# A change to a kernel

A Trainium2 kernel in raw Bass. Each change is traced through the code before it is run; then its result is given, and at the end why.

## The inputs

From the reference program:

~~~python
kernel_name = 'mk_prb_d1_jaxref_r8_40f6f4'
~~~

The reference program's inputs, by name, type and shape:

~~~text
L0_attn_x: float32 [2, 1024, 256]
L0_attn_Wq: float32 [256, 256]
L0_attn_Wk: float32 [64, 256]
L0_attn_Wv: float32 [64, 256]
L0_attn_Wo: float32 [256, 256]
L0_ffn_router_w: float32 [256, 8]
L0_ffn_shared_gate: float32 [256, 256]
L0_ffn_shared_up: float32 [256, 256]
L0_ffn_shared_down: float32 [256, 256]
L0_ffn_w_gate: float32 [8, 256, 128]
L0_ffn_w_up: float32 [8, 256, 128]
L0_ffn_w_down: float32 [8, 128, 256]
~~~

## The kernel

This version passes the check below. Parts that the changes do not touch are left out, as marked.

~~~python
from contextlib import ExitStack
import numpy as np
import concourse.bass as bass
from concourse import mybir
ALU = mybir.AluOpType
ACT = mybir.ActivationFunctionType
AX = mybir.AxisListType
F32 = mybir.dt.float32
BF16 = mybir.dt.bfloat16
P = 128
B, S, E = 2, 1024, 256
H, KV = 32, 8
D = E // H
REP = H // KV
N = B * S
KE = E // P
BLK = 512
NBLK = N // BLK
TB = BLK // P
NT = N // P
EXP = 8
FT = 2 + EXP
EPS = 1e-5
HALF = D // 2
QPART = (0, 0, 0, 1, 2, 1)
KPART = (2, 1, 0, 0, 0, 1)
NP = len(QPART)
SR = NP * D
MR = 3
SH = 64
G = B * KV
KT = S // P
QH = S // BLK
STEPS = QH * KT
UNITS = REP * (S // P) * (S // BLK)
UPS = UNITS // STEPS
LEAD = 4
AHEAD = UNITS + LEAD * UPS
ROT = 4
LSTEPS = 2 * STEPS
TURNS = (G * STEPS - ROT) // LSTEPS
PSLOTS = 4
VW = 32
# ... lines 44 to 52 stand in the diff
    with ctx:
        def sb(name, shape, dt=F32):
            return ctx.enter_context(nc.sbuf_tensor(name, shape, dt))
        def sem(name):
            return ctx.enter_context(nc.semaphore(name))
        bank = [ctx.enter_context(nc.psum_tensor(f"bank{n}", [P, 2 * BLK], F32)) for n in range(4)]
        def pb(n):
            return bank[n // 2][:, (n % 2) * BLK:(n % 2 + 1) * BLK]
        q_stacks = nc.dram_tensor("q_stacks", (NP, G * REP * D, S), BF16).ap()
        k_stacks = nc.dram_tensor("k_stacks", (NP, G * D, S), BF16).ap()
        weights_by_expert = nc.dram_tensor("weights_by_expert", (EXP, N), F32).ap()
        max_rows = nc.dram_tensor("max_rows", (2, 2, 2, MR, S), BF16).ap()
        heads_out = nc.dram_tensor("heads_out", (G, REP, D + 1, S), F32).ap()
        res = sb("res", [P, NT, E])
        xn = sb("xn", [P, NT, E])
        xnT = sb("xnT", [P, KE, N])
# ... lines 69 to 78 stand in the diff
        mix = sb("mix", [P, EXP, FBLK])
        work = sb("work", [P, FT * FBLK + GU * 3 * FBLK])
        parts = sb("parts", [P, 2, 3, BLK], BF16)
        q1 = sb("q1", [P, 2, 2, S], BF16)
        k1 = sb("k1", [P, 2, S], BF16)
        q2 = sb("q2", [P, 2, 2, S], BF16)
        k2 = sb("k2", [P, 2, S], BF16)
# ... lines 86 to 95 left out
        comb = sb("comb", [P, EXP, NT])
        combT = sb("combT", [P, P])
        unit_max = sb("unit_max", [P, 2, UNITS])
        neg_max = sb("neg_max", [P, 2, UNITS // 2])
        neg_maxT = sb("neg_maxT", [REP * KT, P])
        neg_rest = sb("neg_rest", [REP * KT, P])
# ... lines 102 to 108 stand in the diff
        rope_a = [probs[:, n, 0:BLK] for n in range(2)]
        rope_b = [probs[:, n, BLK:2 * BLK] for n in range(2)]
        x_in = [sem(f"x_in{q}") for q in range(NBLK)]
        tables_in, w_qk_in, w_gu_in, w_dn_in = sem("tables_in"), sem("w_qk_in"), sem("w_gu_in"), sem("w_dn_in")
        w_o_in, w_vr_in = sem("w_o_in"), sem("w_vr_in")
        ident_in, tables_k_in, before_in = sem("ident_in"), sem("tables_k_in"), sem("before_in")
        filled = sem("filled")
# ... lines 116 to 118 left out
        qk_ready, qk_read, rope_sum = sem("qk_ready"), sem("qk_read"), sem("rope_sum")
        part1, rest1, part2, part3 = sem("part1"), sem("rest1"), sem("part2"), sem("part3")
        stacked = [sem(f"stacked{n}") for n in range(2)]
        vr_ready, vr_read = sem("vr_ready"), sem("vr_read")
# ... lines 123 to 126 left out
        gu_ready, gu_kept, gu_read, hid_steps, down_done, res_done = (
            sem("gu_ready"), sem("gu_kept"), sem("gu_read"), sem("hid_steps"), sem("down_done"), sem("res_done"))
        qk1_in = [sem(f"qk1_in{n}") for n in range(2)]
        qk2_in = [sem(f"qk2_in{n}") for n in range(2)]
        m_ready, m_done, neg_ready = sem("m_ready"), sem("m_done"), sem("neg_ready")
        s_ready, s_done = sem("s_ready"), sem("s_done")
        rest_done, parts_ready, rows_stored = sem("rest_done"), sem("parts_ready"), sem("rows_stored")
        rows_in = [sem(f"rows_in{n}") for n in range(2)]
        v_ready, pv_done, pv_read = sem("v_ready"), sem("pv_done"), sem("pv_read")
        heads_free = [sem(f"heads_free{n}") for n in range(2)]
        attn_in = [sem(f"attn_in{c}") for c in range(5)]
        den_done, attn_done, o_ready, o_done, out_sent = (
# ... lines 139 to 166 stand in the diff
            return 0 if g == 0 else entries(STEPS * g - LEAD) + 2
        def pair_entry(n):
            return entries(n // 2) + n % 2
        def unit_of(u):
            return u // 4 % KT, u // 2 % 2, u // 32 * 2 + u % 2
# ... lines 172 to 182 stand in the diff
            for t in range(ROT):
                one(t, 0)
            with eng.Fori(0, TURNS) as i:
                for t in range(ROT, ROT + LSTEPS):
# ... lines 187 to 194 stand in the diff
                    does[what](n)
        block = ctx.enter_context(nc.Block())
        @block.sync
        def _(sp):
            xv = x.rearrange("(t p) e -> p t e", p=P)
            at = P + EXP * EXP
            def load_x(q):
                sp.dma_start(res[:, q * TB:(q + 1) * TB, :], xv[:, q * TB:(q + 1) * TB, :]).then_inc(x_in[q], 16)
            load_x(0)
            sp.dma_start(w_qk[:, :, :, :], wqkv).then_inc(w_qk_in, 16)
# ... lines 205 to 209 left out
            sp.wait_ge(x_in[3], 16)
            sp.dma_start(w_gu[:, :, :, :, :], wgu).then_inc(w_gu_in, 16)
            sp.dma_start(w_dn[:, :, :], wdn).then_inc(w_dn_in, 16)
            sp.dma_start(w_o[:, :, :], wo).then_inc(w_o_in, 16)
            def store_parts(r):
                kind, a, q = ROPE[r]
                sp.wait_ge(part3, r + 1)
                for part in range(3):
                    js = [j for j in range(NP) if (QPART if kind == "q" else KPART)[j] == part]
                    js = slice(js[0], js[-1] + 1, js[1] - js[0] if len(js) > 1 else 1)
                    for half in range(1 if kind == "q" else 2):
# ... lines 221 to 229 left out
                        sp.dma_start(to.rearrange("j f s -> f j s"), src.unsqueeze(1).to_broadcast((rows, n, BLK))
                                     ).then_inc(stacked[r % 2], 16)
            def load_mix(blk):
                sp.dma_start(mix[:, :, :], weights_by_expert[:, bass.ds(blk * FBLK, FBLK)].unsqueeze(0).to_broadcast(
                    (P, EXP, FBLK))).then_inc(mix_in, 16)
            def comb_out(_):
                sp.wait_ge(comb_kept, 1)
# ... lines 237 to 251 stand in the diff
                    sp.dma_start(max_rows[n, h // 2, h % 2].rearrange("m (t p) -> t m p", p=P),
                                 neg_parts[h * KT:(h + 1) * KT, :, :]).then_inc(rows_stored, 16)
                sp.wait_ge(rows_stored, 16 * REP * (g + 1) + 32 * REP * i)
                for h in range(2):
                    sp.dma_start(q2[SH * h + SR:SH * h + SR + MR, n, :, :],
                                 max_rows[n, :, h].rearrange("a m s -> m a s")).then_inc(rows_in[n], 16)
            def send_heads(k, g_dyn, i):
                sp.wait_ge(pv_read, k + 1 + 4 * i)
                for j in range(REP):
                    sp.dma_start(heads_out.rearrange("g r d s -> (g r) d s")[
                        bass.ds(g_dyn * REP + j, 1), :, (k % 2) * BLK:(k % 2 + 1) * BLK].rearrange("o d s -> (o d) s"),
                        heads[32 * j:32 * j + D + 1, k % 2, :]).then_inc(heads_free[k % 2], 16)
            def load_heads(c):
                g0, g1, half = PIECES[c]
                for n in range(2):
                    if half is None or half == n:
                        sp.wait_ge(heads_free[n], 16 * REP * (g1 + 1))
                for k0 in range(g0, g1, KV // KE):
                    k1_ = min(g1, k0 + KV // KE)
                    a, b, rows, at = piece_place(k0, k1_, half)
                    src = heads_out.rearrange("g r d s -> (g r) d s")[k0 * REP:k1_ * REP, :, at]
                    to = slice(b * S + at.start, b * S + at.stop)
# ... lines 274 to 296 stand in the diff
                    if g + 1 < G:
                        sp.wait_ge(s_ready, entries(g * STEPS) + (2 * LSTEPS + 2) * i)
                        load_stacks(q2, k2, gd + 1, (g + 1) % 2, qk2_in[(g + 1) % 2])
                    if g + 2 < G:
                        sp.wait_ge(m_ready, UNITS * (g + 1) + 2 * UNITS * i)
                        load_stacks(q1, k1, gd + 2, g % 2, qk1_in[g % 2])
                if s == 11:
# ... lines 304 to 326 stand in the diff
            pool.memset(k2[:, :, :], 1.0).then_inc(filled, 1)
            pool.memset(v_now[:, :, :, :], 1.0).then_inc(filled, 1)
            pool.memset(zeros[:, :], 0.0).then_inc(filled, 1)
            def rope_add(r):
                pool.wait_ge(qk_read, 2 * (r + 1))
                pool.tensor_tensor(rope_a[r % 2], rope_a[r % 2], rope_b[r % 2], ALU.add).then_inc(rope_sum, 1)
            def third_part(r):
                pool.wait_ge(part2, r + 1)
# ... lines 335 to 341 stand in the diff
                pool.tensor_tensor(th, th, gate, ALU.mult).then_inc(hid_steps, 1)
# ... lines 343 to 350 stand in the diff
                        pool.wait_ge(mix_in, 16 * (blk + 1) + 16 * i)
                    pool.wait_ge(hid_steps, done + 3 + grow)
                    pool.tensor_tensor(hid[:, m, :], hid[:, m, :], mix[:, m - 2, :], ALU.mult).then_inc(hid_steps, 1)
            def values(g, n):
                v = v_all[:, :, :, :, :].rearrange("p b k t d -> p (b k) t d")[:, bass.ds(g, 1), :, :].rearrange(
                    "p o t d -> p (o t) d")
                pool.tensor_tensor(v_now[:, n, :, 0:D], v,
                                   zeros[:, 0:KT * D].rearrange("p (t d) -> p t d", t=KT), ALU.add).then_inc(v_ready, 1)
            def split_maxima(g, i):
                ent = turn_entry(g) + 1
                pool.wait_ge(s_done, ent + (2 * LSTEPS + 2) * i)
                if g > 0:
                    pool.wait_ge(rows_stored, 16 * REP * g + 32 * REP * i)
                pool.tensor_tensor(neg_parts[:, 0, :], neg_maxT[:, :], zeros[0:REP * KT, :], ALU.add
                                   ).then_inc(rest_done, 1)
                pool.wait_ge(rest_done, 3 * g + 1 + 6 * i)
                pool.tensor_tensor(neg_parts[:, 1, :], neg_maxT[:, :], neg_parts[:, 0, :], ALU.subtract
                                   ).then_inc(rest_done, 1)
                pool.tensor_tensor(neg_rest[:, :], neg_maxT[:, :], neg_parts[:, 0, :], ALU.subtract
                                   ).then_inc(rest_done, 1)
# ... lines 371 to 384 stand in the diff
                    if g >= 1:
                        pool.wait_ge(pv_done, STEPS * g + LSTEPS * i)
# ... lines 387 to 394 stand in the diff
            at = P + EXP * EXP
            act.dma_start(ident[:, :], tables[:, 0:P]).then_inc(ident_in, 16)
            act.dma_start(cos_sin[:, :, :], tables[:, at:at + 2 * S].rearrange("p (c s) -> p c s", c=2)
                          ).then_inc(tables_in, 16)
            act.dma_start(w_vr[:, :, :], wvr).then_inc(w_vr_in, 16)
            act.dma_start(before[:, :], tables[:, P:P + EXP * EXP]).then_inc(before_in, 16)
            def root(q):
# ... lines 402 to 404 left out
            def keep_turned(q):
                act.wait_ge(turned, 2 * q + 1)
                act.activation(xnT[:, 0, q * BLK:(q + 1) * BLK], pb(4), ACT.Copy).then_inc(turned_a, 1)
            def first_part(r):
                act.wait_ge(rope_sum, r + 1)
                if r >= 2:
                    act.wait_ge(stacked[r % 2], stored(r - 2))
                act.activation(parts[:, r % 2, 0, :], rope_a[r % 2], ACT.Copy).then_inc(part1, 1)
            def second_part(r):
                act.wait_ge(rest1, r + 1)
                act.activation(parts[:, r % 2, 1, :], rope_b[r % 2], ACT.Copy).then_inc(part2, 1)
            def keep_vr(q):
                act.wait_ge(vr_ready, q + 1)
                vr = pb(6)[:, 0:TB * (KV * D + EXP)].rearrange("p (t c) -> p t c", t=TB)
                b, t0 = q // QH, (q % QH) * TB
                act.activation(v_all[:, b, :, t0:t0 + TB, :].rearrange("p k t d -> p t k d"),
                               vr[:, :, 0:KV * D].rearrange("p t (k d) -> p t k d", k=KV), ACT.Copy
                               ).then_inc(vr_read, 1)
                act.activation(logits[:, q * TB:(q + 1) * TB, :], vr[:, :, KV * D:], ACT.Copy).then_inc(vr_read, 1)
            def router_exp(_):
                act.wait_ge(top_max, 1)
                act.activation(rt[:, 1, :, :], rt[:, 0, :, :], ACT.Exp).then_inc(top_exp, 1)
            def keep_comb(_):
                act.wait_ge(comb_turned, 1)
                act.activation(combT[:, :], pb(6)[:, 0:P], ACT.Copy).then_inc(comb_kept, 1)
# ... lines 430 to 454 stand in the diff
                act.activation(heads[:, k % 2, :], pb(6), ACT.Copy).then_inc(pv_read, 1)
            def one(t, i):
                g, s = t // STEPS, t % STEPS
                for n in (2 * t, 2 * t + 1):
                    act.wait_ge(s_ready, pair_entry(n) + 1 + (2 * LSTEPS + 2) * i)
                    if n % 2 == 0 and n >= PSLOTS:
# ... lines 461 to 468 stand in the diff
                    turned_maxima(g + 1, i)
            act.wait_ge(part3, ROPES)
            steps(act, one)
            keep_heads(2 * G - 1, 0)
        @block.vector
        def _(dve):
# ... lines 475 to 479 left out
            def norm(q):
                sl = slice(q * TB, (q + 1) * TB)
                dve.wait_ge(x_in[q], 16)
                for t in range(q * TB, (q + 1) * TB):
                    last = nc.vector.bn_stats(stats[:, t, :], res[:, t, :])
                link(last)
                for t in range(q * TB, (q + 1) * TB):
                    last = nc.vector.bn_aggr(mv[:, t, :], stats[:, t, :])
                link(last)
                nc.vector.tensor_scalar(ln[:, 0, sl], mv[:, sl, 1], EPS, None, ALU.add).then_inc(var_ready, 1)
# ... lines 490 to 498 left out
            def keep_turned(q):
# ... lines 500 to 518 left out
            def router(_):
                dve.wait_ge(vr_read, 2 * NBLK)
# ... lines 521 to 534 left out
                link(nc.vector.tensor_tensor(
                    rank[:, 1], rank[:, 1],
                    before[:, :].rearrange("p (o e j) -> p o e j", o=1, e=EXP).to_broadcast((P, NT, EXP, EXP)), ALU.mult))
                link(nc.vector.tensor_tensor(rank[:, 0], rank[:, 0], rank[:, 1], ALU.add))
                link(nc.vector.tensor_reduce(rt[:, 1, :, :], rank[:, 0], AX.X, ALU.add))
# ... lines 540 to 546 stand in the diff
                g, u = m // UNITS, m % UNITS
                qt, kh, h = unit_of(u)
                if u == 0 and g >= 2:
                    dve.wait_ge(neg_ready, g - 1 + 2 * i)
                dve.wait_ge(m_ready, m + 1 + 2 * UNITS * i)
                col = (h * KT + qt) * 2 + kh
                nc.vector.tensor_reduce(unit_max[:, g % 2, col:col + 1], pb(m_bank(m)), AX.X, ALU.max
                                        ).then_inc(m_done, 1)
                if u == UNITS - 1:
                    dve.wait_ge(m_done, m + 1 + 2 * UNITS * i)
                    if g >= 1:
                        dve.wait_ge(s_ready, turn_entry(g - 1) + 1 + (2 * LSTEPS + 2) * i)
                    nc.vector.tensor_reduce(neg_max[:, g % 2, :],
                                            unit_max[:, g % 2, :].rearrange("p (c k) -> p c k", k=2), AX.X, ALU.max,
                                            negate=True).then_inc(neg_ready, 1)
# ... lines 562 to 589 stand in the diff
            def turn(q):
                pe.wait_ge(xn_ready, TB * (q + 1))
                if q >= 1:
                    pe.wait_ge(turned_a, q)
                    pe.wait_ge(turned_d, q)
                for k in range(KE):
                    for t in range(TB):
                        last = nc.tensor.transpose(pb(4 + k)[:, t * P:(t + 1) * P],
                                                   xn[:, q * TB + t, k * P:(k + 1) * P], ident[:, :])
                    last.then_inc(turned, 1)
            def project(r):
# ... lines 601 to 606 left out
                if r >= 2:
                    pe.wait_ge(qk_read, 2 * (r - 1))
                for rot in range(2):
                    to = pb(2 * (r % 2) + rot)
                    for k in range(KE):
                        if kind == "q":
                            last = nc.tensor.matmul(to, w_qk[:, k, rot, a * P:(a + 1) * P],
                                                    xnT[:, k, q * BLK:(q + 1) * BLK], start=(k == 0), stop=(k == KE - 1))
                        else:
                            for half in range(2):
                                tok = a * S + half * BLK
                                last = nc.tensor.matmul(to[half * SH:(half + 1) * SH, :],
# ... lines 619 to 621 left out
            def values_router(q):
# ... lines 623 to 626 left out
                if q >= 1:
                    pe.wait_ge(vr_read, 2 * q)
                C = KV * D + EXP
                for t in range(TB):
                    for k in range(KE):
                        last = nc.tensor.matmul(pb(6)[:, t * C:(t + 1) * C],
                                                xnT[:, k, q * BLK + t * P:q * BLK + (t + 1) * P],
                                                w_vr[:, k, :], start=(k == 0), stop=(k == KE - 1))
                last.then_inc(vr_ready, 1)
            def turn_comb(_):
                pe.wait_ge(comb_ready, 1)
                pe.wait_ge(vr_read, 2 * NBLK)
                nc.tensor.transpose(pb(6)[:, 0:P], comb[:, :, :].rearrange("p e t -> p (e t)"), ident[:, :]
                                    ).then_inc(comb_turned, 1)
            def feed_forward(blk, j, i):
# ... lines 642 to 651 stand in the diff
                                          xnT[:, k, bass.ds((blk + i) * FBLK, FBLK)], start=(k == 0), stop=(k == KE - 1))
                    if j % UP_MM == UP_MM - 1:
                        mm.then_inc(gu_ready, 1)
# ... lines 655 to 665 stand in the diff
                        mm.then_inc(down_done, 1)
            def unit(m, i):
                g, u = m // UNITS, m % UNITS
# ... lines 669 to 675 stand in the diff
                    pe.wait_ge(turned_a, NBLK)
                    pe.wait_ge(turned_d, NBLK)
                rows = slice(SH * (h % 2), SH * (h % 2) + SH)
                nc.tensor.matmul(pb(m_bank(m)), q1[rows, n, h // 2, qt * P:(qt + 1) * P],
                                 k1[rows, n, kh * BLK:(kh + 1) * BLK], start=True, stop=True).then_inc(m_ready, 1)
            def turn_maxima(g, i):
                ent = turn_entry(g)
                pe.wait_ge(neg_ready, g + 1 + 2 * i)
                if ent >= 2:
                    pe.wait_ge(s_done, ent - 1 + (2 * LSTEPS + 2) * i)
                nc.tensor.transpose(s_slot(ent)[0:REP * KT, 0:P], neg_max[:, g % 2, :], ident[:, :]).then_inc(s_ready, 1)
            def scores(n, i):
# ... lines 688 to 690 left out
                if e >= 2:
                    pe.wait_ge(s_done, e - 1 + (2 * LSTEPS + 2) * i)
                for h in range(2):
                    rows = slice(SH * h, SH * h + SH)
                    last = nc.tensor.matmul(s_slot(e)[:, h * BLK:(h + 1) * BLK], k2[rows, g % 2, kt * P:(kt + 1) * P],
                                            q2[rows, g % 2, n % 2, qh * BLK:(qh + 1) * BLK], start=True, stop=True)
                last.then_inc(s_ready, 1)
            def weigh_values(t, i):
                g, kt, k = t // STEPS, t % KT, t // KT
                if kt == 0 and k >= 1:
                    pe.wait_ge(pv_read, k + 4 * i)
                if t % STEPS == 0:
                    pe.wait_ge(v_ready, g + 1 + 2 * i)
                pe.wait_ge(s_done, pair_entry(2 * t + 1) + 1 + (2 * LSTEPS + 2) * i)
                for h in range(REP):
                    n = 2 * t + h // 2
                    last = nc.tensor.matmul(pb(6)[32 * h:32 * h + 32, :], v_now[:, g % 2, kt, :],
# ... lines 708 to 722 stand in the diff
                for n in range(2):
                    for m in range(AHEAD + UPS * t + 2 * n, AHEAD + UPS * t + 2 * n + 2):
                        if m < G * UNITS:
# ... lines 726 to 762 stand in the diff
    sg, su, eg, eu = a(L0_ffn_shared_gate), a(L0_ffn_shared_up), a(L0_ffn_w_gate), a(L0_ffn_w_up)
    gate = np.concatenate([sg, eg.transpose(1, 0, 2).reshape(E, -1)], 1).reshape(E, FT, P)
    up = np.concatenate([su, eu.transpose(1, 0, 2).reshape(E, -1)], 1).reshape(E, FT, P)
    wgu = np.stack([gate, up], 2).reshape(KE, P, FT, 2, P).transpose(1, 0, 2, 3, 4)
    wdn = np.concatenate([a(L0_ffn_shared_down).reshape(2, P, E), a(L0_ffn_w_down)]).transpose(1, 0, 2)
# ... lines 768 to 779 stand in the diff
    nc = bacc.Bacc("TRN2", target_bir_lowering=False, num_devices=1)
    aps = {k: nc.dram_tensor(k, v.shape, mybir.dt.from_np(v.dtype), kind="ExternalInput").ap()
           for k, v in arrays.items()}
# ... lines 783 to 786 left out
~~~

## The check

Each version is built for the chip and then run in the instruction-level simulator with its race detector on. The run must end, and the outputs must be finite and agree with the reference within bounds. A version can fail by a data race, a semaphore race, a deadlock, NaN or inf, wrong values, a read of memory that it has not written, or a refusal by the build. The simulator fills memory that was never written with NaN and refuses most reads of bytes that still belong to an earlier tile.

## Change 1, to the kernel above

~~~diff
--- before.py
+++ after.py
@@ -44,9 +44,10 @@
 SCALE = 1.0 / float(np.sqrt(D))
 FBLK = N // (TURNS + 1)
 FTB = FBLK // P
-SLOTS = 2 * LSTEPS
 UP_MM = 2 * KE
-DOWN_AT = SLOTS - FT * FTB
+DOWN_AT = UP_MM * FT + 2
+SLOTS = DOWN_AT + FT * FTB
+LAST = G * STEPS - ROT - TURNS * LSTEPS
 GU = 3
 def ffn_attention_block(nc, x, wqkv, wo, wgu, wdn, wvr, tables, out):
     ctx = ExitStack()
@@ -69,10 +70,8 @@
         w_gu = sb("w_gu", [P, KE, FT, 2, P])
         w_dn = sb("w_dn", [P, FT, E])
         w_o = sb("w_o", [P, KE, E])
-        w_qk = sb("w_qk", [P, KE, 2, 2 * P + SH])
         w_vr = sb("w_vr", [P, KE, KV * D + EXP])
-        cos_sin = sb("cos_sin", [P, 2, S])
-        cos_sin_k = sb("cos_sin_k", [P, 2, BLK])
+        early = sb("early", [P, 2 * S + 2 * BLK + KE * 2 * (2 * P + SH)])
         ident = sb("ident", [P, P])
         zeros = sb("zeros", [P, P])
         before = sb("before", [P, EXP * EXP])
@@ -102,7 +101,10 @@
         neg_parts = sb("neg_parts", [REP * KT, MR, P], BF16)
         hid = work[:, 0:FT * FBLK].rearrange("p (m n) -> p m n", m=FT)
         gu = work[:, FT * FBLK:].rearrange("p (o w n) -> p o w n", o=GU, w=3)
-        attnT = work[:, 0:KE * N].rearrange("p (a n) -> p a n", a=KE)
+        cos_sin = early[:, 0:2 * S].rearrange("p (c s) -> p c s", c=2)
+        cos_sin_k = early[:, 2 * S:2 * S + 2 * BLK].rearrange("p (c s) -> p c s", c=2)
+        w_qk = early[:, 2 * S + 2 * BLK:].rearrange("p (k r f) -> p k r f", k=KE, r=2)
+        attnT = early[:, 0:KE * N].rearrange("p (a n) -> p a n", a=KE)
         xflat = xn[:, :, :].rearrange("p t e -> p (t e)")
         denT = xflat.rearrange("p (a n) -> p a n", a=KE)
         rank = xflat[:, 0:2 * NT * EXP * EXP].rearrange("p (w t e j) -> p w t e j", w=2, t=NT, e=EXP)
@@ -139,28 +141,46 @@
             sem("den_done"), sem("attn_done"), sem("o_ready"), sem("o_done"), sem("out_sent"))
         ROPE = []
         for b in range(B):
-            ROPE += [("q", a, QH * b + q) for q in range(QH) for a in range(KE)] + [("k", b, None)]
+            ROPE += [("q", 0, QH * b), ("k", b, None), ("q", 0, QH * b + 1), ("q", 1, QH * b), ("q", 1, QH * b + 1)]
         ROPES = len(ROPE)
         def stored(r):
             return sum(16 * 3 * (1 if ROPE[j][0] == "q" else 2) for j in range(r % 2, r + 1, 2))
+        def ffn_place(t):
+            if ROT <= t < ROT + TURNS * LSTEPS:
+                p = (t - ROT) % LSTEPS
+                return p, range(2 * p, min(2 * p + 2, SLOTS))
+            p = t - ROT - TURNS * LSTEPS
+            if p < 0:
+                return None, ()
+            if p <= DOWN_AT // 2 - 1:
+                return p, range(2 * p, 2 * p + 2)
+            lo = DOWN_AT + 3 * (p - DOWN_AT // 2)
+            return p, range(min(lo, SLOTS), min(lo + 3, SLOTS))
+        def ffn_blk(t):
+            return 0 if t < ROT + TURNS * LSTEPS else TURNS
+        def tiles_up(t):
+            return [j // UP_MM for j in ffn_place(t)[1] if j < UP_MM * FT and j % UP_MM == UP_MM - 1]
+        def steps_before(t, n):
+            p = ffn_place(t)[0]
+            return t - n if p is not None and p >= n else 0
         def hid_count(m):
             return 3 * m + max(m - 2, 0)
         HID = hid_count(FT)
         AHEAD_ORDER = [
-            ("norm", 0), ("turn", 0), ("norm", 1), ("rope", 0), ("turn", 1), ("rope", 1), ("vr", 0), ("rest", 0),
-            ("norm", 2), ("rope", 2), ("rest", 1), ("rope", 3), ("turn", 2), ("rest", 2), ("vr", 1), ("rope", 4),
-            ("rest", 3), ("norm", 3), ("rest", 4), ("loads", 0), ("turn", 3), ("vr", 2), ("vr", 3), ("rope", 5),
-            ("rope", 6), ("rest", 5), ("router", 0), ("rest", 6)]
-        more = [("rope", 7), ("rope", 8), ("rest", 7), ("rope", 9), ("rest", 8), ("rest", 9), ("comb", 0)]
-        slot = 0
-        for p in range(AHEAD // 2):
-            AHEAD_ORDER += [("m", 2 * p), ("m", 2 * p + 1)]
-            if more:
-                AHEAD_ORDER.append(more.pop(0))
-            elif slot < SLOTS:
-                AHEAD_ORDER += [("f", slot), ("f", slot + 1)]
-                slot += 2
-        AHEAD_ORDER += [("f", j) for j in range(slot, SLOTS)]
+            ("norm", 0), ("turn", 0), ("norm", 1), ("turn", 1), ("project", 0), ("rope", 0), ("project", 1), ("rest", 0),
+            ("rope", 1), ("project", 2), ("rest", 1), ("norm", 2), ("rope", 2), ("rest", 2), ("project", 3), ("turn", 2),
+            ("loads", 0), ("norm", 3), ("rope", 3), ("rest", 3), ("turn", 3), ("vr", 0), ("vr", 1), ("vr", 2), ("vr", 3),
+            ("project", 4), ("project", 5), ("router", 0), ("rope", 4), ("rest", 4), ("loads", 1)]
+        more = [x for r in range(5, ROPES) for x in (
+            [("project", r + 1)] * (r + 1 < ROPES) + [("rope", r), ("m", 2), ("rest", r), ("m", 2)])] + [("comb", 0)]
+        m = 0
+        for what, n in more:
+            if what == "m":
+                AHEAD_ORDER += [("m", m), ("m", m + 1)]
+                m += 2
+            else:
+                AHEAD_ORDER.append((what, n))
+        AHEAD_ORDER += [("m", n) for n in range(m, UNITS)] + [("maxima", 0)] + [("m", n) for n in range(UNITS, AHEAD)]
         def entries(t):
             return 1 + 2 * t + min((t + LEAD - 1) // STEPS, G - 1)
         def turn_entry(g):
@@ -172,11 +192,15 @@
         def m_bank(m):
             return 4 + m % 2
         PIECES = [(0, KV, None), (KV, KV + 4, None), (KV + 4, G - 1, None), (G - 1, G, 0), (G - 1, G, 1)]
-        PIECE_STEPS = [G * STEPS - 20, G * STEPS - 19, G * STEPS - 12, G * STEPS - 4]
+        LOAD_STEPS = [G * STEPS - 26, G * STEPS - 25, G * STEPS - 12, G * STEPS - 4]
+        DIVIDE_STEPS = [G * STEPS - 19, G * STEPS - 17, G * STEPS - 7]
+        PROJECT_STEP = G * STEPS - 16
         def piece_place(g0, g1, half):
             b, k = g0 // KV, g0 % KV
             rows = slice(k % 4 * REP * D, (k % 4 + g1 - g0) * REP * D)
             return k // 4, b, rows, slice(0, S) if half is None else slice(half * BLK, (half + 1) * BLK)
+        def out_bank(t):
+            return pb(4 + t % 2 if t < NT // B else t - NT // B)
         def s_slot(e):
             return bank[e % 2]
         def steps(eng, one):
@@ -187,8 +211,6 @@
                     one(t, i)
             for t in range(ROT + TURNS * LSTEPS, G * STEPS):
                 one(t, 0)
-        def place(t):
-            return (t - ROT) % LSTEPS if ROT <= t < ROT + TURNS * LSTEPS else None
         def ahead(**does):
             for what, n in AHEAD_ORDER:
                 if what in does:
@@ -237,15 +259,13 @@
                 sp.dma_start(weights_by_expert.rearrange("e (t p) -> (e t) p", p=P), combT[:, :]
                              ).then_inc(comb_stored, 16)
                 sp.wait_ge(comb_stored, 16)
-                load_mix(0)
             def load_stacks(q_to, k_to, g, n, landed):
-                for h in range(REP):
-                    at = SH * (h % 2)
-                    sp.dma_start(q_to[at:at + SR, n, h // 2, :], q_stacks[:, bass.ds(g * REP * D + h * D, D), :]
-                                 ).then_inc(landed, 16)
                 for h in range(2):
-                    sp.dma_start(k_to[SH * h:SH * h + SR, n, :], k_stacks[:, bass.ds(g * D, D), :]
-                                 ).then_inc(landed, 16)
+                    at = SH * h
+                    sp.dma_start(q_to[at:at + SR, n, :, :].rearrange("r a s -> r (a s)"),
+                                 q_stacks[:, bass.ds(g * REP * D + h * 2 * D, 2 * D), :].rearrange(
+                                     "j (d a) s -> j d (a s)", a=2)).then_inc(landed, 16)
+                    sp.dma_start(k_to[at:at + SR, n, :], k_stacks[:, bass.ds(g * D, D), :]).then_inc(landed, 16)
             def maxima_rows(g, n, i):
                 sp.wait_ge(parts_ready, g + 1 + 2 * i)
                 for h in range(REP):
@@ -274,23 +294,31 @@
                     sp.dma_start(attnT[rows, a, to], src[:, 0:D, :]).then_inc(attn_in[c], 16)
                     sp.dma_start(denT[rows, a, to], src[:, D:D + 1, :].to_broadcast(
                         ((k1_ - k0) * REP, D, at.stop - at.start))).then_inc(attn_in[c], 16)
-            def first_loads(_):
-                for r in (3, 4):
+            def send_out(q):
+                sp.wait_ge(o_done, TB * (q + 1))
+                sp.dma_start(out.rearrange("(t p) e -> p t e", p=P)[:, q * TB:(q + 1) * TB, :],
+                             res[:, q * TB:(q + 1) * TB, :]).then_inc(out_sent, 16)
+            def first_loads(n):
+                if n == 0:
+                    for r in (1, 2):
+                        sp.wait_ge(stacked[r % 2], stored(r))
+                    sp.wait_ge(filled, 4)
+                    load_stacks(q1, k1, 0, 0, qk1_in[0])
+                else:
+                    load_stacks(q1, k1, 1, 1, qk1_in[1])
+                    load_stacks(q2, k2, 0, 0, qk2_in[0])
+            def first_maxima(_):
+                for r in (ROPES - 2, ROPES - 1):
                     sp.wait_ge(stacked[r % 2], stored(r))
-                sp.wait_ge(filled, 4)
-                load_stacks(q1, k1, 0, 0, qk1_in[0])
-                load_stacks(q1, k1, 1, 1, qk1_in[1])
-                load_stacks(q2, k2, 0, 0, qk2_in[0])
-            ahead(rest=store_parts, comb=comb_out, loads=first_loads)
-            for r in (ROPES - 2, ROPES - 1):
-                sp.wait_ge(stacked[r % 2], stored(r))
-            maxima_rows(0, 0, 0)
+                maxima_rows(0, 0, 0)
+            ahead(rest=store_parts, comb=comb_out, loads=first_loads, maxima=first_maxima)
             def one(t, i):
                 g, s = t // STEPS, t % STEPS
                 gd = g + 2 * i
-                if place(t) == 1:
-                    sp.wait_ge(hid_steps, HID + HID * i)
-                    load_mix(i + 1)
+                if ffn_place(t)[0] == 0:
+                    blk = ffn_blk(t)
+                    sp.wait_ge(hid_steps, 1 + HID * blk + HID * i)
+                    load_mix(blk + i)
                 if s == 1 and g >= 1:
                     send_heads(2 * g - 1, gd - 1, i)
                 if s == 4:
@@ -304,23 +332,24 @@
                     send_heads(2 * g, gd, i)
                 if s == 15 and g + 1 < G:
                     maxima_rows(g + 1, (g + 1) % 2, i)
-                for c, at in enumerate(PIECE_STEPS):
+                for c, at in enumerate(LOAD_STEPS):
                     if t == at:
-                        if c == 0:
-                            sp.wait_ge(res_done, TURNS + 1)
                         load_heads(c)
+                if t == G * STEPS - 2:
+                    send_out(0)
+                    send_out(1)
             steps(sp, one)
             send_heads(2 * G - 1, G - 1, 0)
             load_heads(4)
-            ov = out.rearrange("(t p) e -> p t e", p=P)
-            for q in range(NBLK):
-                sp.wait_ge(o_done, TB * (q + 1))
-                sp.dma_start(ov[:, q * TB:(q + 1) * TB, :], res[:, q * TB:(q + 1) * TB, :]).then_inc(out_sent, 16)
+            send_out(2)
+            send_out(3)
             sp.wait_ge(out_sent, 16 * NBLK)
         @block.gpsimd
         def _(pool):
             for n in range(2):
                 pool.sem_inc(heads_free[n], 16 * REP)
+            for done in (hid_steps, down_done, res_done):
+                pool.sem_inc(done, 1)
             pool.memset(q1[:, :, :, :], 0.0).then_inc(filled, 1)
             pool.memset(q2[:, :, :, :], 0.0).then_inc(filled, 1)
             pool.memset(k1[:, :, :], 1.0).then_inc(filled, 1)
@@ -335,7 +364,7 @@
                 pool.tensor_tensor(parts[:, r % 2, 2, :], rope_b[r % 2], parts[:, r % 2, 1, :], ALU.subtract
                                    ).then_inc(part3, 1)
             def hidden(blk, m, i):
-                done, grow = HID * blk + hid_count(m), HID * i
+                done, grow = 1 + HID * blk + hid_count(m), HID * i
                 o = m % GU
                 th, gate, up = gu[:, o, 0, :], gu[:, o, 1, :], gu[:, o, 2, :]
                 pool.wait_ge(gu_kept, 2 * (FT * blk + m + 1) + 2 * FT * i)
@@ -343,8 +372,8 @@
                 pool.wait_ge(hid_steps, done + 1 + grow)
                 pool.tensor_tensor(th, th, gate, ALU.add).then_inc(hid_steps, 1)
                 pool.wait_ge(hid_steps, done + 2 + grow)
-                if m == 0 and blk >= 1:
-                    pool.wait_ge(down_done, blk + i)
+                if m == 0:
+                    pool.wait_ge(down_done, 1 + blk + i)
                 pool.tensor_tensor(hid[:, m, :], th, up, ALU.mult).then_inc(hid_steps, 1)
                 if m >= 2:
                     if m == 2:
@@ -371,14 +400,12 @@
                 pool.wait_ge(rest_done, 3 * g + 3 + 6 * i)
                 pool.tensor_tensor(neg_parts[:, 2, :], neg_rest[:, :], neg_parts[:, 1, :], ALU.subtract
                                    ).then_inc(parts_ready, 1)
-            def hidden_ahead(j):
-                if j % UP_MM == UP_MM - 1 and j < UP_MM * FT:
-                    hidden(0, j // UP_MM, 0)
-            ahead(rope=rope_add, rest=third_part, f=hidden_ahead)
-            pool.wait_ge(vr_read, 2 * NBLK)
-            pool.wait_ge(filled, 6)
-            values(0, 0)
-            split_maxima(0, 0)
+            def first_split(_):
+                pool.wait_ge(vr_read, 2 * NBLK)
+                pool.wait_ge(filled, 6)
+                values(0, 0)
+                split_maxima(0, 0)
+            ahead(rope=rope_add, rest=third_part, maxima=first_split)
             def one(t, i):
                 g, s = t // STEPS, t % STEPS
                 if s == 3 and g + 1 < G:
@@ -387,8 +414,8 @@
                     values(g + 1 + 2 * i, (g + 1) % 2)
                 if s == STEPS - LEAD + 1 and g + 1 < G:
                     split_maxima(g + 1, i)
-                if place(t) is not None and place(t) % 2 and 3 <= place(t) <= 2 * FT + 1:
-                    hidden(1, (place(t) - 3) // 2, i)
+                for m in tiles_up(steps_before(t, 2)):
+                    hidden(ffn_blk(t), m, i)
             steps(pool, one)
         @block.scalar
         def _(act):
@@ -430,25 +457,18 @@
             def keep_gu(blk, m, i):
                 o = m % GU
                 act.wait_ge(gu_ready, FT * blk + m + 1 + FT * i)
-                if m >= GU:
-                    act.wait_ge(hid_steps, HID * blk + hid_count(m - GU + 1) + HID * i)
-                elif blk >= 1:
-                    act.wait_ge(hid_steps, HID * blk + HID * i)
+                act.wait_ge(hid_steps, 1 + HID * blk + (hid_count(m - GU + 1) if m >= GU else 0) + HID * i)
                 act.activation(gu[:, o, 0, :], pb(7)[:, 0:FBLK], ACT.Tanh, scale=0.5).then_inc(gu_kept, 1)
                 act.activation(gu[:, o, 1:3, :], pb(7).rearrange("p (w n) -> p w n", w=2), ACT.Copy, scale=0.5
                                ).then_inc(gu_kept, 1)
-            def gu_ahead(j):
-                if j % UP_MM == UP_MM - 1 and j < UP_MM * FT:
-                    keep_gu(0, j // UP_MM, 0)
-            ahead(norm=root, turn=keep_turned, rope=first_part, rest=second_part, vr=keep_vr, router=router_exp,
-                  comb=keep_comb, f=gu_ahead)
             def turned_maxima(g, i):
                 ent = turn_entry(g)
                 act.wait_ge(s_ready, ent + 1 + (2 * LSTEPS + 2) * i)
                 if g > 0:
                     act.wait_ge(parts_ready, g + 2 * i)
                 act.activation(neg_maxT[:, :], s_slot(ent)[0:REP * KT, 0:P], ACT.Copy).then_inc(s_done, 1)
-            turned_maxima(0, 0)
+            ahead(norm=root, turn=keep_turned, rope=first_part, rest=second_part, vr=keep_vr, router=router_exp,
+                  comb=keep_comb, maxima=lambda _: turned_maxima(0, 0))
             def keep_heads(k, i):
                 act.wait_ge(pv_done, KT * (k + 1) + LSTEPS * i)
                 act.wait_ge(heads_free[k % 2], 16 * REP * (k // 2 + 1) + 32 * REP * i)
@@ -461,8 +481,9 @@
                         act.wait_ge(pv_done, (n - PSLOTS) // 2 + 1 + LSTEPS * i)
                     act.activation(probs[:, n % PSLOTS, :], s_slot(pair_entry(n))[:, :], ACT.Exp, scale=SCALE
                                    ).then_inc(s_done, 1)
-                    if n % 2 == 0 and place(t) is not None and place(t) % 2 == 0 and 2 <= place(t) <= 2 * FT:
-                        keep_gu(1, (place(t) - 2) // 2, i)
+                    if n % 2 == 0:
+                        for m in tiles_up(steps_before(t, 1)):
+                            keep_gu(ffn_blk(t), m, i)
                     if n % 2 == 1 and t >= KT and t % KT == 0:
                         keep_heads(t // KT - 1, i)
                 if s == STEPS - LEAD and g + 1 < G:
@@ -540,7 +561,7 @@
                 nc.vector.scalar_tensor_tensor(comb[:, :, :].rearrange("p e t -> p t e"), rt[:, 1, :, :], 2.0,
                                                rt[:, 0, :, :], ALU.is_lt, ALU.mult).then_inc(comb_ready, 1)
             def add_down(i):
-                dve.wait_ge(down_done, i + 1)
+                dve.wait_ge(down_done, i + 2)
                 r = res[:, bass.ds(i * FTB, FTB), :].rearrange("p t e -> p (t e)")
                 nc.vector.scalar_tensor_tensor(r, pb(7), 2.0, r, ALU.mult, ALU.add).then_inc(res_done, 1)
             def unit(m, i):
@@ -562,28 +583,39 @@
             ahead(norm=norm, turn=keep_turned, rope=rope_products, rest=first_rest, router=router,
                   m=lambda m: unit(m, 0))
             def one(t, i):
-                if place(t) == 0:
-                    add_down(i)
-                elif t == ROT + TURNS * LSTEPS:
-                    add_down(TURNS)
                 for m in range(AHEAD + UPS * t, AHEAD + UPS * (t + 1)):
                     if m < G * UNITS:
                         unit(m, i)
-            steps(dve, one)
-            divided = 0
-            for c, (g0, g1, half) in enumerate(PIECES):
+                p = ffn_place(t)[0]
+                if p is not None and t < ROT + TURNS * LSTEPS and p == LSTEPS - 1:
+                    add_down(i)
+                if t == G * STEPS - 1:
+                    add_down(TURNS)
+                for c, at in enumerate(DIVIDE_STEPS):
+                    if t == at:
+                        divide(c)
+                if PROJECT_STEP < t <= PROJECT_STEP + NT // B:
+                    add_attention(t - PROJECT_STEP - 1)
+            def divide(c):
+                g0, g1, half = PIECES[c]
                 places = [piece_place(k0, min(g1, k0 + 4), half) for k0 in range(g0, g1, 4)]
                 dve.wait_ge(attn_in[c], 32 * len(places))
                 for a, b, rows, at in places:
                     to = slice(b * S + at.start, b * S + at.stop)
                     nc.vector.reciprocal(denT[rows, a, to], denT[rows, a, to]).then_inc(den_done, 1)
-                    divided += 1
-                    dve.wait_ge(den_done, divided)
+                    divided[0] += 1
+                    dve.wait_ge(den_done, divided[0])
                     nc.vector.tensor_tensor(attnT[rows, a, to], attnT[rows, a, to], denT[rows, a, to], ALU.mult
                                             ).then_inc(attn_done, 1)
-            for t in range(NT):
+            def add_attention(t):
                 dve.wait_ge(o_ready, t + 1)
-                nc.vector.tensor_tensor(res[:, t, :], pb(t % 8)[:, 0:E], res[:, t, :], ALU.add).then_inc(o_done, 1)
+                nc.vector.tensor_tensor(res[:, t, :], out_bank(t)[:, 0:E], res[:, t, :], ALU.add).then_inc(o_done, 1)
+            divided = [0]
+            steps(dve, one)
+            divide(3)
+            divide(4)
+            for t in range(NT // B, NT):
+                add_attention(t)
         @block.tensor
         def _(pe):
             pe.wait_ge(ident_in, 16)
@@ -642,10 +674,7 @@
                 if j < UP_MM * FT:
                     m, w, k = j // UP_MM, j % UP_MM // KE, j % KE
                     if m == 0 and j == 0:
-                        if blk == 0:
-                            pe.wait_ge(w_gu_in, 16)
-                        else:
-                            pe.wait_ge(res_done, blk + i)
+                        pe.wait_ge(res_done, 1 + blk + i)
                     elif j % UP_MM == 0:
                         pe.wait_ge(gu_kept, 2 * (FT * blk + m) + 2 * FT * i)
                     mm = nc.tensor.matmul(pb(7)[:, w * FBLK:(w + 1) * FBLK], w_gu[:, k, m, w, :],
@@ -655,11 +684,9 @@
                 elif j >= DOWN_AT:
                     tt, m = (j - DOWN_AT) // FT, (j - DOWN_AT) % FT
                     if j == DOWN_AT:
-                        if blk == 0:
-                            pe.wait_ge(w_dn_in, 16)
                         pe.wait_ge(gu_kept, 2 * FT * (blk + 1) + 2 * FT * i)
                     if tt == 0:
-                        pe.wait_ge(hid_steps, HID * blk + hid_count(m + 1) + HID * i)
+                        pe.wait_ge(hid_steps, 1 + HID * blk + hid_count(m + 1) + HID * i)
                     mm = nc.tensor.matmul(pb(7)[:, tt * E:(tt + 1) * E], hid[:, m, tt * P:(tt + 1) * P],
                                           w_dn[:, m, :], start=(m == 0), stop=(m == FT - 1))
                     if j == SLOTS - 1:
@@ -669,7 +696,7 @@
                 qt, kh, h = unit_of(u)
                 n = g % 2
                 if u == 0:
-                    pe.wait_ge(qk1_in[n], 96 * (g // 2 + 1) + 96 * i)
+                    pe.wait_ge(qk1_in[n], 64 * (g // 2 + 1) + 64 * i)
                 if m >= 2:
                     pe.wait_ge(m_done, m - 1 + 2 * UNITS * i)
                 else:
@@ -708,15 +735,23 @@
                                             probs[:, n % PSLOTS, (h % 2) * BLK:(h % 2 + 1) * BLK],
                                             start=(kt == 0), stop=(kt == KT - 1))
                 last.then_inc(pv_done, 1)
-            ahead(turn=turn, rope=project, vr=values_router, comb=turn_comb, m=lambda m: unit(m, 0),
-                  f=lambda j: feed_forward(0, j, 0))
-            pe.wait_ge(qk_read, 2 * ROPES)
+            def first_maxima(_):
+                pe.wait_ge(qk_read, 2 * ROPES)
+                turn_maxima(0, 0)
+            def project_out(t):
+                for a in range(KE):
+                    last = nc.tensor.matmul(out_bank(t)[:, 0:E], attnT[:, a, t * P:(t + 1) * P], w_o[:, a, :],
+                                            start=(a == 0), stop=(a == KE - 1))
+                last.then_inc(o_ready, 1)
+            ahead(turn=turn, project=project, vr=values_router, comb=turn_comb, m=lambda m: unit(m, 0),
+                  maxima=first_maxima)
             pe.wait_ge(comb_kept, 1)
-            turn_maxima(0, 0)
+            pe.wait_ge(w_gu_in, 16)
+            pe.wait_ge(w_dn_in, 16)
             def one(t, i):
                 g, s = t // STEPS, t % STEPS
                 if s == 0:
-                    pe.wait_ge(qk2_in[g % 2], 96 * (g // 2 + 1) + 96 * i)
+                    pe.wait_ge(qk2_in[g % 2], 64 * (g // 2 + 1) + 64 * i)
                     pe.wait_ge(rows_in[g % 2], 32 * (g // 2 + 1) + 32 * i)
                 scores(2 * t, i)
                 scores(2 * t + 1, i)
@@ -726,37 +761,41 @@
                             unit(m, i)
                     if n == 0 and t >= 1:
                         weigh_values(t - 1, i)
-                    if place(t) is not None:
-                        feed_forward(1, 2 * place(t) + n, i)
+                    for j in ffn_place(t)[1][n:1 + 2 * n]:
+                        feed_forward(ffn_blk(t), j, i)
                 if s == STEPS - LEAD and g + 1 < G:
                     turn_maxima(g + 1, i)
+                if PROJECT_STEP <= t < PROJECT_STEP + NT // B:
+                    o = t - PROJECT_STEP
+                    if o == 0:
+                        pe.wait_ge(w_o_in, 16)
+                        pe.wait_ge(attn_done, 2)
+                        pe.wait_ge(res_done, TURNS + 1)
+                        pe.wait_ge(m_done, G * UNITS)
+                    if o >= 2:
+                        pe.wait_ge(o_done, o - 1)
+                    project_out(o)
             steps(pe, one)
             weigh_values(G * STEPS - 1, 0)
-            pe.wait_ge(w_o_in, 16)
-            for t in range(NT):
-                if t == 0:
-                    pe.wait_ge(pv_read, 2 * G)
-                    pe.wait_ge(m_done, G * UNITS)
-                    pe.wait_ge(s_done, entries(G * STEPS))
-                    pe.wait_ge(res_done, TURNS + 1)
-                if t >= 8:
-                    pe.wait_ge(o_done, t - 7)
+            pe.wait_ge(pv_read, 2 * G)
+            pe.wait_ge(o_done, NT // B)
+            pe.wait_ge(s_done, entries(G * STEPS))
+            pe.wait_ge(res_done, TURNS + 2)
+            for t in range(NT // B, NT):
                 if t % TB == 0:
-                    pe.wait_ge(attn_done, (2, 2, 5, 6)[t // TB])
-                for a in range(KE):
-                    last = nc.tensor.matmul(pb(t % 8)[:, 0:E], attnT[:, a, t * P:(t + 1) * P], w_o[:, a, :],
-                                            start=(a == 0), stop=(a == KE - 1))
-                last.then_inc(o_ready, 1)
+                    pe.wait_ge(attn_done, 5 if t == NT // B else 6)
+                project_out(t)
 def kernel(L0_attn_x, L0_attn_Wq, L0_attn_Wk, L0_attn_Wv, L0_attn_Wo, L0_ffn_router_w, L0_ffn_shared_gate,
            L0_ffn_shared_up, L0_ffn_shared_down, L0_ffn_w_gate, L0_ffn_w_up, L0_ffn_w_down):
     import concourse.bacc as bacc
     from concourse.bass_utils import run_bass_kernel_spmd
     def a(v):
         return np.asarray(v)
+    order = np.arange(E).reshape(KV, 2, 2, D).transpose(0, 2, 3, 1).reshape(-1)
     swap = np.arange(E).reshape(-1, 2, HALF)[:, ::-1].reshape(-1)
     wq, wk, wv = a(L0_attn_Wq), a(L0_attn_Wk), a(L0_attn_Wv)
-    plain = np.concatenate([wq, wk])
-    other = np.concatenate([wq[swap], wk[swap[:KV * D]]])
+    plain = np.concatenate([wq[order], wk])
+    other = np.concatenate([wq[swap[order]], wk[swap[:KV * D]]])
     wqkv = np.stack([plain.T, other.T], 1).reshape(KE, P, 2, -1).transpose(1, 0, 2, 3)
     wvr = np.concatenate([wv.T, a(L0_ffn_router_w)], 1).reshape(KE, P, -1).transpose(1, 0, 2)
     wo = a(L0_attn_Wo).T.reshape(KE, P, E).transpose(1, 0, 2)
@@ -768,12 +807,12 @@
     f = np.float32
     inv = (f(1.0) / np.power(f(10000.0), np.arange(0, D, 2, dtype=f) / f(D))).astype(f)
     angle = np.outer(np.arange(S, dtype=f), inv).astype(f)
-    cos = np.cos(angle).T[np.arange(P) % HALF]
-    sin = np.sin(angle).T[np.arange(P) % HALF]
-    sign = np.where(np.arange(P) % D < HALF, f(-1), f(1))[:, None]
+    def rotation(dim):
+        sign = np.where(dim < HALF, f(-1), f(1))[:, None]
+        return np.cos(angle).T[dim % HALF], np.sin(angle).T[dim % HALF] * sign
     before = np.broadcast_to(np.tril(np.ones((EXP, EXP), f), -1).reshape(1, -1), (P, EXP * EXP))
-    stack = [np.concatenate([v[:SH, :BLK], v[:SH, BLK:]]) for v in (cos, sin * sign)]
-    tables = np.concatenate([np.eye(P, dtype=f), before, cos, sin * sign, *stack], 1).astype(f)
+    stack = [np.concatenate([v[:SH, :BLK], v[:SH, BLK:]]) for v in rotation(np.arange(P) % D)]
+    tables = np.concatenate([np.eye(P, dtype=f), before, *rotation(order[:P] % D), *stack], 1).astype(f)
     arrays = {"x": a(L0_attn_x).reshape(N, E), "wqkv": wqkv, "wo": wo, "wgu": wgu, "wdn": wdn, "wvr": wvr,
               "tables": tables}
     arrays = {k: np.ascontiguousarray(v) for k, v in arrays.items()}
~~~

### Trace

1. Diff inventory.
- Constants: DOWN_AT=4·10+2=42, SLOTS=42+20=62, with FBLK=256, FTB=2, FT=10, TURNS=7, STEPS=16, LSTEPS=32.
- `early` replaces `w_qk`, `cos_sin` and `cos_sin_k`; `attnT` moves there from `work`.
- ROPE order, `ffn_place`, `tiles_up`, `steps_before` and AHEAD_ORDER are new, as are LOAD/DIVIDE/PROJECT steps and `out_bank`.
- SP: merged stack loads, two-part `first_loads`, `first_maxima`, mix loading, early `send_out`.
- Pool: three `sem_inc`, offset counts in `hidden`, `first_split`.
- ACT: `keep_gu` counts. DVE: `add_down` at turn end, `divide` and `add_attention` inside the steps.
- PE: waits 96 become 64, `project_out`, `first_maxima`, moved weight waits.
- Host: `order`, `rotation`.

2. Space and views. Removed: 2·2·320+2·1024+2·512=4352 floats. `early` = 2048+1024+1280=4352, so nothing grows. `attnT` takes 2·2048=4096, in bounds. The views split as 2×1024, 2×512 and 2×2×320. `attnT` no longer touches `work`, which explains the dropped `res_done` wait before the first load.

3. Can `attnT` overwrite tables still in use? The first write is SP at t=230, after `sp.wait_ge(heads_free[n], 16 * REP * (g1 + 1))`, 576. Those heads come from PE work issued after `pe.wait_ge(qk_read, 2 * ROPES)`, so every rope product and projection precedes it. `denT` over `xn` rests on the same chain plus `comb_kept`, which follows the router's `rank` use.

4. Host permutation. `order` puts head 2·hi+lo, dim d at row kv·32+lo·16+2d+hi. The load takes 16 rows from g·32+16h and views "j (d a) s -> j d (a s)"; row 2d+a is hi=a. It lands at partition 64·lo+8j+d, slot hi: the place the old h%2, h//2 gave. The a stride is S and s has step 1, so the merge is legal. `swap[order]` gives each row its rotation partner, and `order[:P] % D` gives matching cosine and sign; the second 128 rows repeat the pattern. K keeps plain order and plain tables. Values agree.

5. Stack semaphores. A load issues 2·2=4 DMAs, 64 counts. Each parity loads once per two groups: 64·(g//2+1)+64i. Group 0 needs ropes 0, 2 (q) and 1 (k); `for r in (1, 2)` waits stacked[1]≥96 and stacked[0]≥48+48=96. Rope 3 is stored only after `("loads", 0)` in SP order, so it cannot fill that count. Group 1 lies in the same a=0 rows. Later groups follow the waits for ropes 8 and 9. `filled` ≥4 covers q1, q2, k1, k2.

6. Ahead order, possible cycle? PE: turn 0, 1, project 0–3, turn 2, 3, vr 0–3, project 4, 5. Project 5 waits `qk_read` 8, meaning rope 3, which DVE runs before keep_turned 3 and router. Project 6 waits 10, rope 4, already ahead on DVE. Afterwards each round is project r+1 (except the last, r=9), rope r, two units, rest r, two units; 5·4=20 units, then comb, 20..63, maxima, 64..79. DVE reaches unit 63 without a maxima transpose, so `neg_ready` 1 arrives. Unit 64 waits qk1_in[1] ≥64, supplied by loads 1. Does the k rope at r=1 have its xnT inputs and k tables? Turns 0 and 1 precede project 1; the detailed waits in project and rope_products are left out, so nothing is concluded from them.

7. Transitions at maxima. PE transposes into bank[0] after all rope reads; ACT's copy waits s_ready 1; Pool waits s_done 1; SP waits parts_ready 1. The order is consistent, and `turned_maxima` is now defined before `ahead` uses it.

8. FFN turn 0 by hand. At p=0 (t=4), SP waits hid_steps ≥1 from the added increment and loads mix 0. PE waits res_done ≥1. Tile 0 ends at j=3, p=1; ACT keeps it at p=2 after hid_steps ≥1; Pool runs hidden at p=3 with down_done ≥1 and leaves hid_steps at 4. Tile 9 ends at p=19, is kept at 20 and is hidden at 21, leaving 1+38=39. Down starts at j=42, p=21, waiting gu_kept 20; m=9 at p=25 waits 39. Slot 61 is p=30, down_done 2. DVE at p=31 waits i+2=2, making res_done 2; turn 1 waits 1+1. A middle turn i=3 starts at hid_steps 115, res_done 4. The gu ring holds three: m=3 waits hid_count(1), tile 0. Slots 40 and 41 issue nothing.

9. Could the added increments be mistaken for completions? For PE's wait on `res_done`, ACT's first wait on `hid_steps` and Pool's wait on `down_done`, the wait of 1 precedes the first real increment by dependency. Waiting for 2 needs both the setup increment and the matmul's. The counts stay unambiguous.

10. Last block, blk=7, t=228..255. p=0..20 gives slots 0..41; p=21 gives 42..44; p=27 gives 60,61. The slice `[n:1 + 2 * n]` takes one then up to two. SP waits 1+38·7=267 before mix 7; pool waits mix_in 128. PE's final down makes down_done 9, and DVE at 255 waits TURNS+2=9, giving res_done 9. PE asks for 9 only after the steps.

11. Early output projection. DVE's last unit is 1023 at t=235. SP loads pieces 0 and 1 at 230 and 231; DVE divides at 237 and 239. Batch 0 needs attn_done 2, both column halves. PE at 240 waits attn_done 2, res_done 8 (1+7 loop blocks) and m_done 1024, so banks 4 and 5 are free. For o≥2, `pe.wait_ge(o_done, o - 1)` frees tile o−2's bank. DVE adds at 241..248; res tiles 0..7 were finished before res_done 8, carried through o_ready. Does DVE's block at 237 starve SP? SP's t=230 load depends on groups 0..7, long finished.

12. Later pieces. Piece 2 loads at 244, after group 14's second half is sent at 241; DVE divides at 249. Piece 3 is loaded at 252, and DVE takes it after add_down. attn_done totals: 2, 3, 4, 5, 6. Tiles 8..11 wait 5, tiles 12..15 wait 6, matching their halves.

13. Tail banks. Tiles 8..15 use pb(0)..pb(7) once each. s_done frees 0–3, o_done ≥8 frees 4–5, pv_read 32 frees 6, res_done 9 frees 7. The Trainium skill's PSUM page says two engines on one bank and quadrant at once collide; each reader here is waited for. `send_out(0)` and `(1)` at t=254 wait o_done 4 and 8, and touch tiles 0..7 while add_down(7) touches 14 and 15.

14. Weighing. No printed line fails. The riskiest new access is PE writing banks 4 and 5 while the steps still run, closed by `pe.wait_ge(m_done, G * UNITS)` and the o_done waits. Residual doubt lies in omitted waits for reordered ropes. The forecast is a pass.

Verdict before the run: it passes the check (chance of passing: 83 in 100).

### Result

The version passed the check.

## Why change 1 passed

A near version deadlocked:

~~~text
DeadlockException: Deadlock detected!
simulate(): machine quiescent with 54 timeline(s) still parked — deadlock:
  core 0 I-1425: parked on SemWait { wait: SyncWait { sync_type: semaphore, id: 152, ant_name: Some("s_ready"), wait_mode: sem_ge_imm, wait_value: Some(476), wait_reg: None }, receive_overhead_ns: 4 }
  core 0 I-2572: parked on SemWait { wait: SyncWait { sync_type: semaphore, id: 149, ant_name: Some("m_ready"), wait_mode: sem_ge_imm, wait_value: Some(1001), wait_reg: None }, receive_overhead_ns: 7 }
[cut]
~~~

From that version to this one:

~~~diff
--- before.py
+++ after.py
@@ -153,7 +153,8 @@
             if p < 0:
                 return None, ()
-            first = (SLOTS - 2 * (LAST - 2))
-            lo = 3 * min(p, first) + 2 * max(p - first, 0)
-            return p, range(min(lo, SLOTS), min(lo + (3 if p < first else 2), SLOTS))
+            if p <= DOWN_AT // 2 - 1:
+                return p, range(2 * p, 2 * p + 2)
+            lo = DOWN_AT + 3 * (p - DOWN_AT // 2)
+            return p, range(min(lo, SLOTS), min(lo + 3, SLOTS))
         def ffn_blk(t):
             return 0 if t < ROT + TURNS * LSTEPS else TURNS
~~~

The place most likely to break was the last feed-forward block, where 62 slots must fit into 28 steps. PE's `pe.wait_ge(gu_kept, 2 * (FT * blk + m) + 2 * FT * i)` needs the previous tile kept. ACT keeps it one step later (`tiles_up(steps_before(t, 1))`), behind an `ACT.Exp` that needs that later step's scores.

`if p <= DOWN_AT // 2 - 1:` returns slots 2p and 2p+1, so tile m ends at p=2m+1 and the next starts at p=2m+2, after PE has issued that step's scores. Three slots per step begin only at p=21, where the slots are down matmuls. Slot 51 (m=9) falls at p=24, while Pool's `hidden` for tile 9 is at p=21.

The near version had `first`=62−2·26=10 and gave three slots per step from p=0. At p=1 (t=229), slot 3 ends tile 0 and slot 4 waits for it to be kept in the same step. ACT at t=230 waits `s_ready` 475+1=476. DVE at t=230 waits for unit 80+4·230=1000, `m_ready` 1001. Both values match the message; PE as the blocked party is read from the code, since the printed lines do not include its wait. The rule is a wait cycle between in-order queues, from the code and the message.

On a chip. No chip run of this version is shown, and a pass in the simulator leaves that open.

The trace in hindsight. The forecast was right. Steps 8 and 10 decided it: step 8 has tile 0 ending at p=1 and kept at p=2, and step 10 gives "p=0..20 gives slots 0..41" with three slots only from 42. The recounts agree: 4352 floats, 64 per load, `hid_steps` 267, slots 60 and 61 at p=27, `attn_done` 2 to 6. Step 10 never asks whether three up slots per step would close a cycle, and step 14 names banks 4 and 5 as the riskiest place, not this spacing. Step 6 left the detailed waits of the k rope open because their lines are left out; the pass settles that doubt for the simulator only.

To carry over. When matmul slots are repacked into fewer steps, check for each tile whether its successor starts in the step where it ends, while the engine that frees the bank acts a step later behind work the matmul queue has not yet issued.
